# A change to a kernel

A Trainium2 kernel in raw Bass. Each change is traced through the code before it is run; then its result is given, and at the end why.

## The inputs

The reference program's inputs, by name, type and shape:

~~~text
x: float32 [2, 512, 128]
ctx_768: float32 [2, 154, 96]
L0_attn_W_zf: float32 [128, 64]
L0_attn_b_zf: float32 [64]
L0_attn_W_hf: float32 [128, 64]
L0_attn_b_hf: float32 [64]
L0_attn_W_zs: float32 [128, 64]
L0_attn_b_zs: float32 [64]
L0_attn_W_hs: float32 [128, 64]
L0_attn_b_hs: float32 [64]
L0_attn_W_g: float32 [128, 128]
L0_attn_b_g: float32 [128]
L0_xattn_Wq: float32 [128, 512]
L0_xattn_Wk: float32 [96, 512]
L0_xattn_Wv: float32 [96, 512]
L0_xattn_Wo: float32 [512, 128]
L0_xattn_bo: float32 [128]
L0_ffn_gate_w: float32 [128, 8]
L0_ffn_ew1: float32 [8, 128, 256]
L0_ffn_ew2: float32 [8, 128, 256]
L0_ffn_ew3: float32 [8, 256, 128]
L0_ffn_sw1: float32 [128, 256]
L0_ffn_sw2: float32 [128, 256]
L0_ffn_sw3: float32 [256, 128]
~~~

## The kernel

This version passes the check below. Parts that the changes do not touch are left out, as marked.

~~~python
# ... lines 1 to 3 stand in the diff
F32 = mybir.dt.float32
F32R = mybir.dt.float32r
BF16 = mybir.dt.bfloat16
U32 = mybir.dt.uint32
ALU = mybir.AluOpType
ACT = mybir.ActivationFunctionType
AX_X = mybir.AxisListType.X
P = 128
D = 128
BATCH, SEQ = 2, 512
TOK = BATCH * SEQ
TILES = TOK // P
TPB = SEQ // P
CH = 64
CTX, CL = 96, 154
CTX_ROWS = BATCH * CL
HEADS, DH = 8, 64
INNER = HEADS * DH
HL = HEADS * CL
NCH = (HL + P - 1) // P
HPU = 4
E, H = 8, 256
HC = H // P
UPE = BATCH * HC
UNITS = (E + 1) * UPE
EPS = 1e-5
CTX_CUT = 4
CTX_TILE = CTX_ROWS // CTX_CUT
GROUPS = [(0, 4), (4, 4), (8, NCH - 8)]
def rows_of(c):
    return min(P, HL - c * P)
def f32(ap):
    return ap.bitcast(F32)
def split_product(nc, dst, lhs, rhs, start=True, stop=True, **kw):
    nc.tensor.matmul(dst, lhs[0], rhs[0], start=start, stop=False, **kw)
    nc.tensor.matmul(dst, lhs[0], rhs[1], start=False, stop=False, **kw)
    return nc.tensor.matmul(dst, lhs[1], rhs[0], start=False, stop=stop, **kw)
def decoder_block(nc, x, ctx_in, w_zf, b_zf, w_hf, b_hf, w_zs, b_zs, w_hs, b_hs, w_g, b_g,
                  w_q, w_k, w_v, w_o, b_o, w_gate, ew1, ew2, ew3, sw1, sw2, sw3, scratch, out):
    with ExitStack() as ctx:
        def sb(name, shape, dt=F32):
            return ctx.enter_context(nc.sbuf_tensor(name, shape, dt))
        def sem(name):
            return ctx.enter_context(nc.semaphore(name))
# ... lines 48 to 53 stand in the diff
        xn = sb("xn", [P, TILES, D])
        stats = sb("stats", [P, TILES, 6])
# ... lines 56 to 58 left out
        xnT = sb("xnT", [P, TOK])
        x_hi, x_lo = sb("x_hi", [P, TOK], F32R), sb("x_lo", [P, TOK], F32R)
        wz, wh, wg = sb("wz", [P, P]), sb("wh", [P, P]), sb("wg", [P, P])
        bz, bh, bg = sb("bz", [P, 1]), sb("bh", [P, 1]), sb("bg", [P, 1])
        zT, decayT, driveT = sb("zT", [P, TOK]), sb("decayT", [P, TOK]), sb("driveT", [P, TOK])
        hT, gateT, yT = sb("hT", [P, TOK]), sb("gateT", [P, TOK]), sb("yT", [P, TOK])
        ctx_rows = sb("ctx_rows", [CTX_TILE, CTX_CUT, CTX])
        ctxT_hi, ctxT_lo = sb("ctxT_hi", [CTX, CTX_ROWS], F32R), sb("ctxT_lo", [CTX, CTX_ROWS], F32R)
        wq, wk, wv = sb("wq", [P, INNER]), sb("wk", [CTX, INNER]), sb("wv", [CTX, INNER])
        wk_hi, wk_lo = sb("wk_hi", [CTX, INNER], F32R), sb("wk_lo", [CTX, INNER], F32R)
        wv_hi, wv_lo = sb("wv_hi", [CTX, INNER], F32R), sb("wv_lo", [CTX, INNER], F32R)
        wo = sb("wo", [P, 4, D])
        wqT = sb("wqT", [P, 4, D])
        kT, vT = sb("kT", [P, 4, CTX_ROWS]), sb("vT", [P, 4, CTX_ROWS])
        A_hi, A_lo = sb("A_hi", [P, BATCH, HEADS, CL], F32R), sb("A_lo", [P, BATCH, HEADS, CL], F32R)
        UT = sb("UT", [P, BATCH, HEADS, CL])
        U = sb("U", [P, BATCH, NCH, D])
        bo_rows = sb("bo_rows", [P, D])
# ... lines 77 to 81 left out
        gate_w = sb("gate_w", [P, E])
# ... lines 83 to 86 left out
        gap = sb("gap", [P, TILES])
        second = sb("second", [P, TILES])
        norm1, p1, p2 = sb("norm1", [P, TILES]), sb("p1", [P, TILES]), sb("p2", [P, TILES])
        mask1, mask2 = sb("mask1", [P, E, TILES]), sb("mask2", [P, E, TILES])
        w_tok = sb("w_tok", [P, E, TILES])
        w_rows = sb("w_rows", [E * TILES, P])
        share = [sb(f"share{p}", [P, TOK]) for p in range(2)]
        w_raw = [sb(f"w_raw{p}", [P, 3 * H]) for p in range(2)]
        w_hi = [sb(f"w_hi{p}", [P, 3 * H], F32R) for p in range(2)]
        w_lo = [sb(f"w_lo{p}", [P, 3 * H], F32R) for p in range(2)]
        sil, prod = sb("sil", [P, 2, 512]), sb("prod", [P, 2, 512])
# ... lines 98 to 104 stand in the diff
        wk_in, wv_in, wq_in, wo_in = (sem(n) for n in ("wk_in", "wv_in", "wq_in", "wo_in"))
        consts = sem("consts")
        dve_step = sem("dve_step")
        var_ready, rstd_ready, xn_ready = sem("var_ready"), sem("rstd_ready"), sem("xn_ready")
        xt_mm, xt_evac = sem("xt_mm"), sem("xt_evac")
        z_mm, hh_mm, z_ready, scan_ready = (sem(n) for n in ("z_mm", "hh_mm", "z_ready", "scan_ready"))
        gate_mm, gate_ready, y_ready, ytok_mm, x1_ready = (
            sem(n) for n in ("gate_mm", "gate_ready", "y_ready", "ytok_mm", "x1_ready"))
        prep_mm, prep_evac, prep_lo = sem("prep_mm"), sem("prep_evac"), sem("prep_lo")
        wkv_hi, wkv_lo, gw_split, first_hi, first_lo = (
# ... lines 115 to 120 stand in the diff
        pt_mm, pt0_evac, pt_evac, pv_mm, x2_ready = (
            sem(n) for n in ("pt_mm", "pt0_evac", "pt_evac", "pv_mm", "x2_ready"))
        xt3_mm, xt3_hi, xt3_lo = (sem(n) for n in ("xt3_mm", "xt3_hi", "xt3_lo"))
        logit_mm, logit_read, gap_ready, second_ready = (
            sem(n) for n in ("logit_mm", "logit_read", "gap_ready", "second_ready"))
        w_tok_ready, w_mm, w_rows_ready, w_stored = (
            sem(n) for n in ("w_tok_ready", "w_mm", "w_rows_ready", "w_stored"))
        share_in = [sem(f"share_in{p}") for p in range(2)]
        ew_in = [sem(f"ew_in{p}") for p in range(2)]
        h1_mm, h2_mm, o_mm, sil_ready, prod_ready, hid_ready = (
            sem(n) for n in ("h1_mm", "h2_mm", "o_mm", "sil_ready", "prod_ready", "hid_ready"))
        moe_evac, fin_mm, out_ready, stored = (
            sem(n) for n in ("moe_evac", "fin_mm", "out_ready", "stored"))
        x_view = x.rearrange("b (t p) d -> b p t d", p=P)
        out_view = out.rearrange("b (t p) d -> b p t d", p=P)
        col = lambda v: v.rearrange("(n a) -> n a", a=1)
        row = lambda v: v.rearrange("(a n) -> a n", a=1)
        block = ctx.enter_context(nc.Block())
        @block.sync
        def _(sp):
# ... lines 141 to 145 left out
            def load_share(p, e):
                sp.dma_start(share[p][:], scratch[bass.ds(e, 1), :].broadcast_to([P, TOK])).then_inc(share_in[p], 16)
            for b in range(BATCH):
                sp.dma_start(x_tok[:, b * TPB:(b + 1) * TPB, :], x_view[b]).then_inc(x_in[b], 16)
            sp.dma_start(wz[:, 0:CH], w_zf).then_inc(wzh_in, 16)
# ... lines 151 to 159 stand in the diff
            sp.wait_ge(w_rows_ready, 1)
            sp.dma_start(scratch.rearrange("e (t p) -> (e t) p", p=P), w_rows[:]).then_inc(w_stored, 16)
            sp.wait_ge(w_stored, 16)
            load_share(1, 0)
            load_share(0, 1)
            with sp.Fori(0, 2) as i:
                for j in range(2):
                    n = 2 * i + (4 + j)
                    sp.wait_ge(w_split_lo, 6 * i + (3 + 3 * j))
                    load_expert(j, ew1[n - 1], ew2[n - 1], ew3[n - 1])
                    sp.wait_ge(hid_ready, 8 * i + (8 + 4 * j))
                    load_share(1 - j, n - 2)
            sp.wait_ge(w_split_lo, 15)
            load_expert(0, ew1[E - 1], ew2[E - 1], ew3[E - 1])
            for n in (E - 1, E):
                sp.wait_ge(hid_ready, UPE * (n - 1))
# ... lines 176 to 201 stand in the diff
                                        ALU.pow).then_inc(rstd_ready, 1)
            def low_half(n, dst, src, hi):
                pool.wait_ge(wkv_hi, n + 1)
                nc.gpsimd.tensor_tensor(dst, src, f32(hi), ALU.subtract).then_inc(wkv_lo, 1)
            rsqrt(0, 0, TPB)
            low_half(0, wk_lo[:], wk[:], wk_hi[:])
            rsqrt(1, TPB, TILES)
            low_half(1, wv_lo[:], wv[:], wv_hi[:])
            pool.wait_ge(gw_in, 16)
# ... lines 211 to 223 stand in the diff
                view = probs[:, t % 3, hh * HPU:(hh + 1) * HPU, :]
                nc.gpsimd.tensor_tensor(view, view, inv_sum[:, s, :].unsqueeze(2).broadcast_to([P, HPU, CL]),
                                        ALU.mult).then_inc(pn_ready, 1)
            normalise(0, 0)
            pool.wait_ge(bo_in, 16)
# ... lines 229 to 233 left out
            for t in range(TILES + 2):
# ... lines 235 to 238 left out
                if t + 2 < TILES:
                    normalise(t + 2, 0)
            def weigh(u, k, par, least):
                n = k // HC
# ... lines 243 to 256 stand in the diff
                    for k in range(UPE):
                        weigh(8 * i + (UPE * (2 - par) + k), k, par, UPE)
        @block.scalar
        def _(act):
# ... lines 261 to 270 stand in the diff
                act.wait_ge(prep_mm, r + 1)
                copy(dst, src, scale).then_inc(prep_evac, 1)
            def prep_kv(r, kv):
                prep(r, kv[:, (r - 1) % 4, :], bank[r % 4][:, 0:CTX_ROWS])
            def prep_merged(r, dst):
                prep(r, dst[:, :, (r - 10) % HEADS, :],
# ... lines 277 to 323 stand in the diff
                if t >= 3:
                    act.wait_ge(pt_mm, 3 * (t - 2))
                for q in range(HPU):
                    ins = nc.scalar.activation(probs[:, t % 3, hh * HPU + q, :],
                                               bank[2 * hh + q // 2][:, (q % 2) * CL:(q % 2 + 1) * CL], ACT.Exp,
                                               bias=neg_max[:, s, q:q + 1], accum_out=row_sum[:, s, q:q + 1])
                ins.then_inc(exp_done, 1)
# ... lines 331 to 337 stand in the diff
                        copy(U[:, b, 8, :], src[:, 0:D])
                        copy(U[0:rows_of(9), b, 9, :], src[0:rows_of(9), D:2 * D]).then_inc(u_evac, 1)
            def evac_pt(t):
                act.wait_ge(pt_mm, 3 * t + 1)
# ... lines 342 to 367 stand in the diff
                    act.wait_ge(prod_ready, u - 1)
                nc.scalar.activation(sil[:, k % 2, :], bank[k % 2][:], ACT.Silu).then_inc(sil_ready, 1)
            def high_half(u, k, least):
                act.wait_ge(hid_ready, u + 1)
                if least >= 4:
                    act.wait_ge(o_mm, u - 3)
                copy(hid_hi[:, k, :], hidden[:, k % 2, :]).then_inc(hi_ready, 1)
# ... lines 375 to 382 left out
            def stages(n, par, first, last, uses=None):
                for k in range(UPE):
                    u = UPE * n + k
                    least = k if first else UPE + k
                    silu(u, k, least)
                    if k >= 1 and not first and not last:
                        split_next(n, k, 1 - par, uses)
                    if least >= 1:
                        high_half(u - 1, (k - 1) % UPE, least - 1)
            stages(0, 0, True, False)
            with act.Fori(0, E // 2 - 1) as i:
                stages(2 * i + 1, 1, False, False, 48 * i + 96)
# ... lines 395 to 404 stand in the diff
            def step(ins):
                steps[0] += 1
                ins.then_inc(dve_step, 1)
            def settle():
                dve.wait_ge(dve_step, steps[0])
# ... lines 410 to 418 left out
            def normalise(n, t0, t1):
                dve.wait_ge(rstd_ready, n + 1)
                for t in range(t0, t1):
                    ins = nc.vector.tensor_scalar(xn[:, t, :], x_tok[:, t, :], moments[:, t, 0:1],
                                                  rstd[:, t:t + 1], ALU.subtract, ALU.mult)
                ins.then_inc(xn_ready, 1)
            def half(b):
                return slice(b * SEQ, (b + 1) * SEQ)
# ... lines 427 to 443 stand in the diff
                                             ALU.mult, ALU.add).then_inc(scan_ready, 1)
            def gated(b):
                dve.wait_ge(gate_ready, b + 1)
                dve.wait_ge(scan_ready, b + 1)
                nc.vector.tensor_tensor(yT[:, half(b)], gateT[:, half(b)], hT[:, half(b)],
                                        ALU.mult).then_inc(y_ready, 1)
            def residual1(b):
# ... lines 451 to 457 stand in the diff
                dve.wait_ge(prep_evac, 10 + h + 1)
                nc.vector.tensor_tensor(A_lo[:, :, h, :],
                                        bank[(10 + h) % 4][:, 0:CTX_ROWS].rearrange("p (b l) -> p b l", b=BATCH),
# ... lines 461 to 483 stand in the diff
                for j in range(2):
                    ins = nc.vector.tensor_reduce(neg_max[:, s, 2 * j:2 * j + 2],
                                                  bank[2 * hh + j][:, 0:2 * CL].rearrange("p (h l) -> p h l", l=CL),
                                                  AX_X, ALU.max, negate=True)
                ins.then_inc(max_ready, 1)
# ... lines 489 to 492 left out
            def evac_pt(t, g):
                c0, n = GROUPS[g]
                dve.wait_ge(pt_mm, 3 * t + g + 1)
                if g == 1 and t >= 2:
                    dve.wait_ge(pv_mm, t - 1)
                src = bank[5]
                if g == 1:
                    nc.vector.tensor_copy(probsT[:, t % 2, c0:c0 + n, :],
                                          src[:].rearrange("p (c d) -> p c d", d=P)).then_inc(pt_evac, 1)
                else:
                    nc.vector.tensor_copy(probsT[:, t % 2, 8, :], src[:, 0:P])
                    nc.vector.tensor_copy(probsT[0:rows_of(9), t % 2, 9, :],
                                          src[0:rows_of(9), P:2 * P]).then_inc(pt_evac, 1)
            def residual2(t):
                dve.wait_ge(pv_mm, t + 1)
                nc.vector.tensor_tensor(x_tok[:, t, :], x_tok[:, t, :], bank[6 + t % 2][:, 0:D],
# ... lines 509 to 516 stand in the diff
            def top2(t):
                dve.wait_ge(logit_mm, t + 1)
                nc.vector.tensor_copy(logits[:, t, :], bank[6 + t % 2][:, D:D + E]).then_inc(logit_read, 1)
                dve.wait_ge(logit_read, t + 1)
                step(nc.vector.max(top_v[:, t, :], logits[:, t, :]))
                settle()
# ... lines 523 to 558 stand in the diff
            dve.wait_ge(second_ready, 1)
            step(nc.vector.tensor_scalar(norm1[:], second[:], 1.0, None, ALU.add))
            settle()
            step(nc.vector.reciprocal(p1[:], norm1[:]))
            settle()
            step(nc.vector.tensor_tensor(p2[:], second[:], p1[:], ALU.mult))
            step(nc.vector.tensor_tensor(mask1[:], mask1[:], p1[:].unsqueeze(1).broadcast_to([P, E, TILES]), ALU.mult))
            settle()
            step(nc.vector.tensor_tensor(mask2[:], mask2[:], p2[:].unsqueeze(1).broadcast_to([P, E, TILES]), ALU.mult))
            settle()
            nc.vector.tensor_tensor(w_tok[:], mask1[:], mask2[:], ALU.add).then_inc(w_tok_ready, 1)
            dve.wait_ge(w_mm, 1)
            nc.vector.tensor_copy(w_rows[:], bank[4][0:E * TILES, 0:P]).then_inc(w_rows_ready, 1)
            def gated_up(u, k, least):
                dve.wait_ge(sil_ready, u + 1)
                dve.wait_ge(h2_mm, u + 1)
                if least >= 2:
                    dve.wait_ge(hid_ready, u - 1)
                nc.vector.tensor_tensor(prod[:, k % 2, :], sil[:, k % 2, :], bank[2 + k % 2][:],
                                        ALU.mult).then_inc(prod_ready, 1)
            def low_half(u, k):
                dve.wait_ge(hi_ready, u + 1)
                nc.vector.tensor_tensor(hid_lo[:, k, :], hidden[:, k % 2, :], f32(hid_hi[:, k, :]),
                                        ALU.subtract).then_inc(lo_ready, 1)
            def split_next(n, k, par):
                dve.wait_ge(w_split_hi, 3 * n + (k - 3))
                part = slice((k - 1) * H, k * H)
                nc.vector.tensor_tensor(w_lo[par][:, part], w_raw[par][:, part], f32(w_hi[par][:, part]),
                                        ALU.subtract).then_inc(w_split_lo, 1)
            def stages(n, par, first, last):
                for k in range(UPE):
                    u = UPE * n + k
                    least = k if first else UPE + k
                    gated_up(u, k, least)
                    if least >= 1:
                        low_half(u - 1, (k - 1) % UPE)
                    if k >= 1 and not first and not last:
                        split_next(n, k, 1 - par)
            stages(0, 0, True, False)
            with dve.Fori(0, E // 2 - 1) as i:
                stages(2 * i + 1, 1, False, False)
# ... lines 600 to 614 stand in the diff
                if r >= 4:
                    pe.wait_ge(prep_evac, r - 3)
                if r == 4:
                    pe.wait_ge(prep_lo, 1)
                if 14 <= r < 22:
                    pe.wait_ge(prep_lo, r - 12)
            def project_ctx(r, hi, lo):
                c = slice((r - 1) % 4 * P, ((r - 1) % 4 + 1) * P)
                prep_wait(r)
                split_product(nc, bank[r % 4][:, 0:CTX_ROWS], (hi[:, c], lo[:, c]),
                              (ctxT_hi[:], ctxT_lo[:])).then_inc(prep_mm, 1)
            def merge(r, w, kv):
                h = (r - 10) % HEADS
                prep_wait(r)
                rows = slice((h % 2) * DH, (h % 2 + 1) * DH)
                nc.tensor.matmul(bank[r % 4][:, 0:CTX_ROWS], w[rows, h // 2, :], kv[rows, h // 2, :],
# ... lines 631 to 666 stand in the diff
                for g, (c0, n) in enumerate(GROUPS):
# ... lines 668 to 680 stand in the diff
                ins = turn(bank[0][0:CTX, c * CTX_TILE:(c + 1) * CTX_TILE], ctx_rows[:, c, :], CTX_TILE)
            ins.then_inc(prep_mm, 1)
            turn_tiles(0, 0)
# ... lines 684 to 721 stand in the diff
                    pe.wait_ge(exp_done, s - 1)
                elif hh == 0:
                    pe.wait_ge(prep_evac, 26)
                    pe.wait_ge(prep_lo, 9)
                if t % TPB == 0 and hh == 0:
                    pe.wait_ge(x_lo_ready, 1 + t // TPB)
                cols = slice(t * P, (t + 1) * P)
                for j in range(2):
                    h0 = hh * HPU + 2 * j
                    rhs = [a[:, t // TPB, h0:h0 + 2, :].rearrange("p h l -> p (h l)") for a in (A_hi, A_lo)]
                    ins = split_product(nc, bank[2 * hh + j][:, 0:2 * CL], (x_hi[:, cols], x_lo[:, cols]), rhs)
                ins.then_inc(s_mm, 1)
# ... lines 734 to 747 stand in the diff
                    pe.wait_ge(pt_evac, 2 * t + 1)
                c0, n = GROUPS[g]
                flat = probs[:, t % 3, :, :].rearrange("p h l -> p (h l)")
                for c in range(c0, c0 + n):
                    m = rows_of(c)
                    ins = turn(bank[4 if g == 0 else 5][0:m, (c - c0) * P:(c - c0) * P + P],
# ... lines 754 to 797 left out
            def down(u, k, par):
                n, c = k // HC, k % HC
                part = slice(2 * H + c * P, 2 * H + (c + 1) * P)
                pe.wait_ge(lo_ready, u + 1)
                split_product(nc, bank[6 + n][:], (w_hi[par][:, part], w_lo[par][:, part]),
                              (hid_hi[:, k, :], hid_lo[:, k, :]), start=False, stop=False,
                              skip_group_check=True).then_inc(o_mm, 1)
# ... lines 805 to 810 stand in the diff
            for t in range(TILES + 2):
# ... lines 812 to 835 left out
            turn(bank[4][0:E * TILES, 0:P], w_tok[:].rearrange("p e t -> p (e t)")).then_inc(w_mm, 1)
            pe.wait_ge(logit_read, TILES)
            for n in range(BATCH):
                nc.tensor.matmul(bank[6 + n][:], zeros[:, 0:P], zeros[:], start=True, stop=False,
                                 skip_group_check=True)
# ... lines 841 to 867 stand in the diff
        "L0_ffn_ew2", "L0_ffn_ew3", "L0_ffn_sw1", "L0_ffn_sw2", "L0_ffn_sw3"]
def kernel(**inputs):
    import numpy as _np
# ... lines 871 to 883 left out
~~~

## The check

Each version is built for the chip and then run in the instruction-level simulator with its race detector on. The run must end, and the outputs must be finite and agree with the reference within bounds. A version can fail by a data race, a semaphore race, a deadlock, NaN or inf, wrong values, a read of memory that it has not written, or a refusal by the build. The simulator fills memory that was never written with NaN and refuses most reads of bytes that still belong to an earlier tile.

## Change 1, to the kernel above

~~~diff
--- before.py
+++ after.py
@@ -1,3 +1,4 @@
+import math
 from contextlib import ExitStack
 import concourse.bass as bass
 from concourse import mybir
@@ -48,6 +49,7 @@
         bank = [ctx.enter_context(nc.psum_tensor(f"bank{i}", [P, 512], F32)) for i in range(8)]
         ident = sb("ident", [P, P])
         minus_half = sb("minus_half", [P, TILES])
+        euler = sb("euler", [P, TILES])
         zeros = sb("zeros", [1, 512], BF16)
         expert_ids = sb("expert_ids", [P, E])
         x_tok = sb("x_tok", [P, TILES, D])
@@ -98,7 +100,7 @@
         hidden = sb("hidden", [P, 2, 512])
         hid_hi, hid_lo = sb("hid_hi", [P, UPE, 512], F32R), sb("hid_lo", [P, UPE, 512], F32R)
         moeT = sb("moeT", [P, TOK])
-        out_tok = sb("out_tok", [P, TILES, D])
+        z_bank, h_bank = (bank[6], bank[4]), (bank[7], bank[5])
         x_in = [sem(f"x_in{b}") for b in range(BATCH)]
         wzh_in, wg_in, bias_in, ctx_in_s, bo_in, gw_in = (
             sem(n) for n in ("wzh_in", "wg_in", "bias_in", "ctx_in", "bo_in", "gw_in"))
@@ -115,6 +117,7 @@
             sem(n) for n in ("wkv_hi", "wkv_lo", "gw_split", "first_hi", "first_lo"))
         u_mm, u_evac, x_lo_ready, bo_added, w_split_hi, w_split_lo = (
             sem(n) for n in ("u_mm", "u_evac", "x_lo_ready", "bo_added", "w_split_hi", "w_split_lo"))
+        ones_ready = sem("ones_ready")
         hi_ready, lo_ready = sem("hi_ready"), sem("lo_ready")
         s_mm, max_ready, exp_done, inv_ready, pn_ready = (
             sem(n) for n in ("s_mm", "max_ready", "exp_done", "inv_ready", "pn_ready"))
@@ -151,9 +154,18 @@
             sp.dma_start(wz[:, CH:P], w_zs).then_inc(wzh_in, 16)
             sp.dma_start(wh[:, 0:CH], w_hf).then_inc(wzh_in, 16)
             sp.dma_start(wh[:, CH:P], w_hs).then_inc(wzh_in, 16)
+            sp.dma_start(bz[0:CH, :], col(b_zf)).then_inc(bias_in, 16)
+            sp.dma_start(bz[CH:P, :], col(b_zs)).then_inc(bias_in, 16)
+            sp.dma_start(bh[0:CH, :], col(b_hf)).then_inc(bias_in, 16)
+            sp.dma_start(bh[CH:P, :], col(b_hs)).then_inc(bias_in, 16)
+            sp.dma_start(bg[:], col(b_g)).then_inc(bias_in, 16)
             sp.dma_start(wg[:], w_g).then_inc(wg_in, 16)
+            sp.dma_start(wq[:], w_q).then_inc(wq_in, 16)
+            sp.dma_start(wo[:], w_o.rearrange("(c p) n -> p c n", p=P)).then_inc(wo_in, 16)
+            sp.dma_start(gate_w[:], w_gate).then_inc(gw_in, 16)
             load_expert(0, sw1, sw2, sw3)
             load_expert(1, ew1[0], ew2[0], ew3[0])
+            sp.dma_start(bo_rows[:], row(b_o).broadcast_to([P, D])).then_inc(bo_in, 16)
             for n in (2, 3):
                 sp.wait_ge(first_lo, n - 1)
                 load_expert(n % 2, ew1[n - 1], ew2[n - 1], ew3[n - 1])
@@ -176,26 +188,20 @@
                 load_share(n % 2, n - 1)
             for b in range(BATCH):
                 sp.wait_ge(out_ready, b + 1)
-                sp.dma_start(out_view[b], out_tok[:, b * TPB:(b + 1) * TPB, :]).then_inc(stored, 16)
+                sp.dma_start(out_view[b], x_tok[:, b * TPB:(b + 1) * TPB, :]).then_inc(stored, 16)
             sp.wait_ge(stored, 16 * BATCH)
         @block.gpsimd
         def _(pool):
             nc.gpsimd.memset(ident[:], 0.0).then_inc(consts, 1)
             nc.gpsimd.memset(minus_half[:], -0.5).then_inc(consts, 1)
+            nc.gpsimd.memset(euler[:], math.e).then_inc(consts, 1)
             nc.gpsimd.iota(expert_ids[:], pattern=[[1, E]], base=0, channel_multiplier=0,
                            allow_small_or_imprecise_dtypes=True).then_inc(consts, 1)
             nc.gpsimd.memset(zeros[:], 0.0).then_inc(consts, 1)
-            pool.wait_ge(consts, 4)
+            pool.wait_ge(consts, 5)
             nc.gpsimd.affine_select(out=ident[:], in_=ident[:], compare_op=ALU.not_equal, fill=1.0,
                                     base=0, pattern=[[-1, P]], channel_multiplier=1).then_inc(consts, 1)
-            pool.dma_start(bz[0:CH, :], col(b_zf)).then_inc(bias_in, 16)
-            pool.dma_start(bz[CH:P, :], col(b_zs)).then_inc(bias_in, 16)
-            pool.dma_start(bh[0:CH, :], col(b_hf)).then_inc(bias_in, 16)
-            pool.dma_start(bh[CH:P, :], col(b_hs)).then_inc(bias_in, 16)
-            pool.dma_start(bg[:], col(b_g)).then_inc(bias_in, 16)
-            pool.dma_start(gate_w[:], w_gate).then_inc(gw_in, 16)
-            pool.dma_start(bo_rows[:], row(b_o).broadcast_to([P, D])).then_inc(bo_in, 16)
-            pool.wait_ge(consts, 5)
+            pool.wait_ge(consts, 6)
             def rsqrt(n, t0, t1):
                 pool.wait_ge(var_ready, n + 1)
                 nc.gpsimd.tensor_tensor(rstd[:, t0:t1], var_eps[:, t0:t1], minus_half[:, t0:t1],
@@ -211,13 +217,16 @@
             nc.gpsimd.tensor_copy(gw_hi[:], gate_w[:]).then_inc(gw_split, 1)
             pool.wait_ge(gw_split, 1)
             nc.gpsimd.tensor_tensor(gw_lo[:], gate_w[:], f32(gw_hi[:]), ALU.subtract).then_inc(gw_split, 1)
-            for p in range(2):
+            nc.gpsimd.memset(share[0][:], 1.0).then_inc(ones_ready, 1)
+            def split_first(p):
                 pool.wait_ge(ew_in[p], 48)
                 nc.gpsimd.tensor_copy(w_hi[p][:], w_raw[p][:]).then_inc(first_hi, 1)
                 pool.wait_ge(first_hi, p + 1)
                 nc.gpsimd.tensor_tensor(w_lo[p][:], w_raw[p][:], f32(w_hi[p][:]), ALU.subtract).then_inc(first_lo, 1)
+            split_first(0)
             rsqrt(2, 0, TPB)
             rsqrt(3, TPB, TILES)
+            split_first(1)
             def normalise(t, hh):
                 s = 2 * t + hh
                 pool.wait_ge(inv_ready, s + 1)
@@ -243,14 +252,16 @@
                 pool.wait_ge(prod_ready, u + 1)
                 if least >= 2:
                     pool.wait_ge(lo_ready, u - 1)
-                if par is None:
-                    ins = nc.gpsimd.tensor_copy(hidden[:, k % 2, :], prod[:, k % 2, :])
-                else:
-                    ins = nc.gpsimd.tensor_tensor(hidden[:, k % 2, :], prod[:, k % 2, :],
-                                                  share[par][:, n * SEQ:(n + 1) * SEQ], ALU.mult)
-                ins.then_inc(hid_ready, 1)
+                nc.gpsimd.tensor_tensor(hidden[:, k % 2, :], prod[:, k % 2, :],
+                                        share[par][:, n * SEQ:(n + 1) * SEQ], ALU.mult).then_inc(hid_ready, 1)
+            def second_power():
+                pool.wait_ge(gap_ready, 1)
+                nc.gpsimd.tensor_tensor(second[:], euler[:], gap[:], ALU.pow).then_inc(second_ready, 1)
+            pool.wait_ge(ones_ready, 1)
             for k in range(UPE):
-                weigh(k, k, None, k)
+                weigh(k, k, 0, k)
+                if k == 0:
+                    second_power()
             with pool.Fori(0, E // 2) as i:
                 for par in (1, 0):
                     pool.wait_ge(share_in[par], 16 * i + 16)
@@ -261,10 +272,8 @@
             act.dma_start(ctx_rows[:], ctx_in.rearrange("b l c -> (b l) c").rearrange("(c p) n -> p c n", p=CTX_TILE)
                           ).then_inc(ctx_in_s, 16)
             act.dma_start(wk[:], w_k).then_inc(wk_in, 16)
+            act.preload_act_table(ACT.Sigmoid)
             act.dma_start(wv[:], w_v).then_inc(wv_in, 16)
-            act.dma_start(wq[:], w_q).then_inc(wq_in, 16)
-            act.dma_start(wo[:], w_o.rearrange("(c p) n -> p c n", p=P)).then_inc(wo_in, 16)
-            act.preload_act_table(ACT.Sigmoid)
             def copy(dst, src, scale=1.0):
                 return nc.scalar.activation(dst, src, ACT.Copy, scale=scale)
             def prep(r, dst, src, scale=1.0):
@@ -277,47 +286,43 @@
                      bank[r % 4][:, 0:CTX_ROWS].rearrange("p (b l) -> p b l", b=BATCH))
             def forget_gate(b):
                 act.wait_ge(z_mm, b + 1)
-                nc.scalar.activation(zT[:, b * SEQ:(b + 1) * SEQ], bank[6][:], ACT.Sigmoid,
+                nc.scalar.activation(zT[:, b * SEQ:(b + 1) * SEQ], z_bank[b][:], ACT.Sigmoid,
                                      bias=bz[:, 0:1]).then_inc(z_ready, 1)
             def out_gate(b):
                 act.wait_ge(gate_mm, b + 1)
-                nc.scalar.activation(gateT[:, b * SEQ:(b + 1) * SEQ], bank[6][:], ACT.Sigmoid,
+                nc.scalar.activation(gateT[:, b * SEQ:(b + 1) * SEQ], z_bank[b][:], ACT.Sigmoid,
                                      bias=bg[:, 0:1]).then_inc(gate_ready, 1)
             def evac_xt(n, b, dst):
                 act.wait_ge(xt_mm, n + 1)
-                copy(dst[:, b * SEQ:(b + 1) * SEQ], bank[4 + b][:]).then_inc(xt_evac, 1)
+                src = bank[4 + b] if n < 2 else z_bank[b]
+                copy(dst[:, b * SEQ:(b + 1) * SEQ], src[:]).then_inc(xt_evac, 1)
             act.wait_ge(wk_in, 16)
             copy(wk_hi[:], wk[:]).then_inc(wkv_hi, 1)
             prep(0, ctxT_hi[:], bank[0][0:CTX, 0:CTX_ROWS])
+            evac_xt(0, 0, xnT)
+            prep_kv(1, kT)
+            evac_xt(1, 1, xnT)
             act.wait_ge(wv_in, 16)
             copy(wv_hi[:], wv[:]).then_inc(wkv_hi, 1)
-            evac_xt(0, 0, xnT)
-            prep_kv(1, kT)
-            prep_kv(2, kT)
-            evac_xt(1, 1, xnT)
             act.wait_ge(bias_in, 80)
             forget_gate(0)
+            prep_kv(2, kT)
+            forget_gate(1)
             prep_kv(3, kT)
             prep_kv(4, kT)
-            forget_gate(1)
-            for r in range(5, 9):
-                prep_kv(r, vT)
-            prep(9, wqT[:].rearrange("p c d -> p (c d)"), bank[1][:], scale=DH ** -0.5)
-            prep_merged(10, A_hi)
-            prep_merged(11, A_hi)
             out_gate(0)
-            for r in range(12, 15):
-                prep_merged(r, A_hi)
+            prep_kv(5, vT)
+            prep_kv(6, vT)
             out_gate(1)
             act.preload_act_table(ACT.Exp)
-            for r in range(15, 18):
+            prep_kv(7, vT)
+            prep_kv(8, vT)
+            prep(9, wqT[:].rearrange("p c d -> p (c d)"), bank[1][:], scale=DH ** -0.5)
+            for r in range(10, 18):
                 prep_merged(r, A_hi)
-            for r in range(18, 22):
+            evac_xt(2, 0, x_hi)
+            for r in range(18, 26):
                 prep_merged(r, UT)
-            evac_xt(2, 0, x_hi)
-            for r in range(22, 26):
-                prep_merged(r, UT)
-            evac_xt(3, 1, x_hi)
             def exps(t, hh):
                 s = 2 * t + hh
                 act.wait_ge(max_ready, s + 1)
@@ -331,7 +336,7 @@
             def evac_u(b):
                 for g, (c0, n) in enumerate(GROUPS):
                     act.wait_ge(u_mm, 3 * b + g + 1)
-                    src = bank[6 + (3 * b + g) % 2]
+                    src = h_bank[(3 * b + g) % 2]
                     if g < 2:
                         copy(U[:, b, c0:c0 + n, :], src[:].rearrange("p (c d) -> p c d", d=D)).then_inc(u_evac, 1)
                     else:
@@ -342,26 +347,19 @@
                 if t >= 2:
                     act.wait_ge(pv_mm, t - 1)
                 copy(probsT[:, t % 2, 0:4, :], bank[4][:].rearrange("p (c d) -> p c d", d=P)).then_inc(pt0_evac, 1)
-            def high_half3(t):
-                act.wait_ge(xt3_mm, t + 1)
-                copy(x_hi[:, t * P:(t + 1) * P], bank[4 + (t == TILES - 1)][:, 0:P]).then_inc(xt3_hi, 1)
             exps(0, 0)
             exps(0, 1)
             evac_u(0)
+            evac_xt(3, 1, x_hi)
             exps(1, 0)
             evac_u(1)
             exps(1, 1)
-            for t in range(TILES + 2):
-                if t < TILES:
-                    evac_pt(t)
+            for t in range(TILES):
+                evac_pt(t)
                 if t + 2 < TILES:
                     exps(t + 2, 0)
-                if t >= 2:
-                    high_half3(t - 2)
-                if t + 2 < TILES:
                     exps(t + 2, 1)
-            act.wait_ge(gap_ready, 1)
-            nc.scalar.activation(second[:], gap[:], ACT.Exp).then_inc(second_ready, 1)
+            act.preload_act_table(ACT.Silu)
             def silu(u, k, least):
                 act.wait_ge(h1_mm, u + 1)
                 if least >= 2:
@@ -395,10 +393,12 @@
                 stages(2 * i + 2, 0, False, False, 48 * i + 96)
             stages(E - 1, 1, False, False, 48 * (E // 2 + 1))
             stages(E, 0, False, True)
-            high_half(UNITS - 1, UPE - 1, UNITS - 1)
-            for b in range(BATCH):
+            def evac_moe(b):
                 act.wait_ge(o_mm, UNITS - 2 + 2 * b)
                 copy(moeT[:, b * SEQ:(b + 1) * SEQ], bank[6 + b][:]).then_inc(moe_evac, 1)
+            evac_moe(0)
+            high_half(UNITS - 1, UPE - 1, UNITS - 1)
+            evac_moe(1)
         @block.vector
         def _(dve):
             steps = [0]
@@ -427,17 +427,17 @@
             for b in range(BATCH):
                 dve.wait_ge(x_in[b], 16)
                 moments_of(b * TPB, (b + 1) * TPB)
-                normalise(b, b * TPB, (b + 1) * TPB)
-                if b == 0:
-                    dve.wait_ge(prep_evac, 1)
-                    nc.vector.tensor_tensor(ctxT_lo[:], bank[0][0:CTX, 0:CTX_ROWS], f32(ctxT_hi[:]),
-                                            ALU.subtract).then_inc(prep_lo, 1)
+            normalise(0, 0, TPB)
+            dve.wait_ge(prep_evac, 1)
+            nc.vector.tensor_tensor(ctxT_lo[:], bank[0][0:CTX, 0:CTX_ROWS], f32(ctxT_hi[:]),
+                                    ALU.subtract).then_inc(prep_lo, 1)
+            normalise(1, TPB, TILES)
             dve.wait_ge(bias_in, 80)
             for b in range(BATCH):
                 dve.wait_ge(z_ready, b + 1)
                 step(nc.vector.tensor_scalar(decayT[:, half(b)], zT[:, half(b)], -1.0, 1.0, ALU.mult, ALU.add))
                 dve.wait_ge(hh_mm, b + 1)
-                step(nc.vector.scalar_tensor_tensor(driveT[:, half(b)], bank[7][:], bh[:, 0:1], zT[:, half(b)],
+                step(nc.vector.scalar_tensor_tensor(driveT[:, half(b)], h_bank[b][:], bh[:, 0:1], zT[:, half(b)],
                                                     ALU.add, ALU.mult))
                 settle()
                 nc.vector.tensor_tensor_scan(hT[:, half(b)], decayT[:, half(b)], driveT[:, half(b)], 0.0,
@@ -451,7 +451,7 @@
                 tiles = slice(b * TPB, (b + 1) * TPB)
                 dve.wait_ge(ytok_mm, b + 1)
                 nc.vector.tensor_tensor(x_tok[:, tiles, :], x_tok[:, tiles, :],
-                                        bank[7][:].rearrange("p (t d) -> p t d", d=D), ALU.add).then_inc(x1_ready, 1)
+                                        h_bank[b][:].rearrange("p (t d) -> p t d", d=D), ALU.add).then_inc(x1_ready, 1)
                 dve.wait_ge(x1_ready, b + 1)
                 moments_of(b * TPB, (b + 1) * TPB)
             def low_half_a(h):
@@ -461,23 +461,17 @@
                                         f32(A_hi[:, :, h, :]), ALU.subtract).then_inc(prep_lo, 1)
             def low_half_x(b):
                 dve.wait_ge(xt_evac, 2 + b + 1)
-                nc.vector.tensor_tensor(x_lo[:, half(b)], bank[4 + b][:], f32(x_hi[:, half(b)]),
+                nc.vector.tensor_tensor(x_lo[:, half(b)], z_bank[b][:], f32(x_hi[:, half(b)]),
                                         ALU.subtract).then_inc(x_lo_ready, 1)
             gated(0)
-            for h in range(3):
-                low_half_a(h)
+            gated(1)
             residual1(0)
-            gated(1)
             normalise(2, 0, TPB)
-            for h in range(3, 5):
-                low_half_a(h)
             residual1(1)
-            low_half_a(5)
             normalise(3, TPB, TILES)
-            for h in range(6, HEADS):
+            for h in range(HEADS):
                 low_half_a(h)
             low_half_x(0)
-            low_half_x(1)
             def row_max(t, hh):
                 s = 2 * t + hh
                 dve.wait_ge(s_mm, s + 1)
@@ -509,8 +503,10 @@
                                         ALU.add).then_inc(x2_ready, 1)
                 dve.wait_ge(x2_ready, t + 1)
                 moments_of(t, t + 1)
-            def low_half3(t):
+            def split_xt3(t):
                 cols = slice(t * P, (t + 1) * P)
+                dve.wait_ge(xt3_mm, t + 1)
+                nc.vector.tensor_copy(x_hi[:, cols], bank[4 + (t == TILES - 1)][:, 0:P]).then_inc(xt3_hi, 1)
                 dve.wait_ge(xt3_hi, t + 1)
                 nc.vector.tensor_tensor(x_lo[:, cols], bank[4 + (t == TILES - 1)][:, 0:P], f32(x_hi[:, cols]),
                                         ALU.subtract).then_inc(xt3_lo, 1)
@@ -523,36 +519,37 @@
                 step(nc.vector.max_index(top_i[:, t, :], top_v[:, t, :], logits[:, t, :]))
             row_max(0, 0)
             row_max(0, 1)
+            low_half_x(1)
             inverse(0, 0)
             row_max(1, 0)
             inverse(0, 1)
             row_max(1, 1)
             inverse(1, 0)
             dve.wait_ge(bo_added, 1)
-            for t in range(TILES + 3):
+            for t in range(TILES + 2):
+                if t < TILES:
+                    evac_pt(t, 1)
                 if t + 1 < TILES:
                     inverse(t + 1, 1)
+                if t + 2 < TILES:
+                    row_max(t + 2, 0)
                 if 2 <= t < TILES + 2:
                     normalise(2 * BATCH + t - 2, t - 2, t - 1)
-                if t >= 3:
-                    top2(t - 3)
-                if t < TILES:
-                    evac_pt(t, 1)
-                if t + 2 < TILES:
-                    row_max(t + 2, 0)
                 if t < TILES:
                     evac_pt(t, 2)
                 if 2 <= t < TILES + 2:
-                    low_half3(t - 2)
+                    split_xt3(t - 2)
                 if t + 2 < TILES:
                     row_max(t + 2, 1)
                     inverse(t + 2, 0)
                 if 1 <= t <= TILES:
                     residual2(t - 1)
+                if 2 <= t < TILES + 2:
+                    top2(t - 2)
             settle()
             nc.vector.tensor_tensor(gap[:], top_v[:, :, 1], top_v[:, :, 0], ALU.subtract).then_inc(gap_ready, 1)
             ids = expert_ids[:].unsqueeze(2).broadcast_to([P, E, TILES])
-            dve.wait_ge(consts, 5)
+            dve.wait_ge(consts, 6)
             for mask, place in ((mask1, 0), (mask2, 1)):
                 step(nc.vector.tensor_tensor(mask[:], ids, top_i[:, :, place].unsqueeze(1).broadcast_to([P, E, TILES]),
                                              ALU.is_equal))
@@ -600,15 +597,17 @@
                 stages(2 * i + 2, 0, False, False)
             stages(E - 1, 1, False, False)
             stages(E, 0, False, True)
-            low_half(UNITS - 1, UPE - 1)
-            for b in range(BATCH):
+            def residual3(b):
                 tiles = slice(b * TPB, (b + 1) * TPB)
                 dve.wait_ge(fin_mm, b + 1)
-                nc.vector.tensor_tensor(out_tok[:, tiles, :], x_tok[:, tiles, :],
+                nc.vector.tensor_tensor(x_tok[:, tiles, :], x_tok[:, tiles, :],
                                         bank[4 + b][:].rearrange("p (t d) -> p t d", d=D), ALU.add).then_inc(out_ready, 1)
+            low_half(UNITS - 1, UPE - 1)
+            residual3(0)
+            residual3(1)
         @block.tensor
         def _(pe):
-            pe.wait_ge(consts, 5)
+            pe.wait_ge(consts, 6)
             def turn(dst, src, n=P):
                 return nc.tensor.transpose(dst, src, ident[0:n, 0:n])
             def prep_wait(r):
@@ -631,36 +630,30 @@
                                  start=True, stop=True).then_inc(prep_mm, 1)
             def turn_tiles(n, b):
                 pe.wait_ge(xn_ready, n + 1)
+                if n >= 2:
+                    pe.wait_ge(gate_ready, b + 1)
+                dst = bank[4 + b] if n < 2 else z_bank[b]
                 for t in range(TPB):
-                    ins = turn(bank[4 + b][:, t * P:(t + 1) * P], xn[:, b * TPB + t, :])
+                    ins = turn(dst[:, t * P:(t + 1) * P], xn[:, b * TPB + t, :])
                 ins.then_inc(xt_mm, 1)
             def gate_inputs(b):
                 cols = slice(b * SEQ, (b + 1) * SEQ)
                 pe.wait_ge(wzh_in, 64)
                 pe.wait_ge(xt_evac, b + 1)
-                if b:
-                    pe.wait_ge(z_ready, b)
-                nc.tensor.matmul(bank[6][:], wz[:], xnT[:, cols], start=True, stop=True).then_inc(z_mm, 1)
-                if b:
-                    pe.wait_ge(scan_ready, b)
-                nc.tensor.matmul(bank[7][:], wh[:], xnT[:, cols], start=True, stop=True).then_inc(hh_mm, 1)
+                nc.tensor.matmul(z_bank[b][:], wz[:], xnT[:, cols], start=True, stop=True).then_inc(z_mm, 1)
+                nc.tensor.matmul(h_bank[b][:], wh[:], xnT[:, cols], start=True, stop=True).then_inc(hh_mm, 1)
             def out_gate(b):
                 if b == 0:
                     pe.wait_ge(wg_in, 16)
-                    pe.wait_ge(z_ready, 2)
-                else:
-                    pe.wait_ge(gate_ready, 1)
+                pe.wait_ge(z_ready, b + 1)
                 pe.wait_ge(scan_ready, b + 1)
-                nc.tensor.matmul(bank[6][:], wg[:], hT[:, b * SEQ:(b + 1) * SEQ],
+                nc.tensor.matmul(z_bank[b][:], wg[:], hT[:, b * SEQ:(b + 1) * SEQ],
                                  start=True, stop=True).then_inc(gate_mm, 1)
             def turn_y(b):
                 pe.wait_ge(y_ready, b + 1)
-                if b == 0:
-                    pe.wait_ge(scan_ready, 2)
-                else:
-                    pe.wait_ge(x1_ready, 1)
+                pe.wait_ge(scan_ready, b + 1)
                 for t in range(TPB):
-                    ins = turn(bank[7][:, t * P:(t + 1) * P], yT[:, b * SEQ + t * P:b * SEQ + (t + 1) * P])
+                    ins = turn(h_bank[b][:, t * P:(t + 1) * P], yT[:, b * SEQ + t * P:b * SEQ + (t + 1) * P])
                 ins.then_inc(ytok_mm, 1)
             def turn_u(b):
                 flat = UT[:, b, :, :].rearrange("p h l -> p (h l)")
@@ -668,13 +661,12 @@
                     q = 3 * b + g
                     if q == 0:
                         pe.wait_ge(prep_evac, 26)
-                        pe.wait_ge(gate_ready, 2)
                         pe.wait_ge(x1_ready, 2)
                     if q >= 2:
                         pe.wait_ge(u_evac, q - 1)
                     for c in range(c0, c0 + n):
                         m = rows_of(c)
-                        ins = turn(bank[6 + q % 2][0:m, (c - c0) * P:(c - c0) * P + P], flat[:, c * P:c * P + m])
+                        ins = turn(h_bank[q % 2][0:m, (c - c0) * P:(c - c0) * P + P], flat[:, c * P:c * P + m])
                     ins.then_inc(u_mm, 1)
             pe.wait_ge(ctx_in_s, 16)
             for c in range(CTX_CUT):
@@ -684,38 +676,33 @@
             pe.wait_ge(wkv_lo, 1)
             pe.wait_ge(prep_lo, 1)
             project_ctx(1, wk_hi, wk_lo)
-            project_ctx(2, wk_hi, wk_lo)
             turn_tiles(1, 1)
             gate_inputs(0)
+            project_ctx(2, wk_hi, wk_lo)
+            gate_inputs(1)
             project_ctx(3, wk_hi, wk_lo)
             project_ctx(4, wk_hi, wk_lo)
-            gate_inputs(1)
+            out_gate(0)
             pe.wait_ge(wkv_lo, 2)
-            for r in range(5, 9):
-                project_ctx(r, wv_hi, wv_lo)
+            project_ctx(5, wv_hi, wv_lo)
+            project_ctx(6, wv_hi, wv_lo)
+            out_gate(1)
+            project_ctx(7, wv_hi, wv_lo)
+            project_ctx(8, wv_hi, wv_lo)
+            turn_y(0)
             pe.wait_ge(wq_in, 16)
             prep_wait(9)
             for c in range(4):
                 ins = turn(bank[1][:, c * P:(c + 1) * P], wq[:, c * P:(c + 1) * P])
             ins.then_inc(prep_mm, 1)
+            turn_y(1)
             pe.wait_ge(prep_evac, 10)
-            merge(10, wqT, kT)
-            merge(11, wqT, kT)
-            out_gate(0)
-            for r in range(12, 15):
+            for r in range(10, 18):
                 merge(r, wqT, kT)
-            turn_y(0)
-            out_gate(1)
-            for r in range(15, 18):
-                merge(r, wqT, kT)
-            turn_y(1)
+            turn_tiles(2, 0)
             pe.wait_ge(wo_in, 16)
-            for r in range(18, 22):
+            for r in range(18, 26):
                 merge(r, wo, vT)
-            turn_tiles(2, 0)
-            for r in range(22, 26):
-                merge(r, wo, vT)
-            turn_tiles(3, 1)
             def scores(t, hh):
                 s = 2 * t + hh
                 if t >= 1:
@@ -734,14 +721,15 @@
             def turn_probs(t, g):
                 if g == 0:
                     pe.wait_ge(pn_ready, 2 * t + 2)
+                    if t == 0:
+                        pe.wait_ge(x_lo_ready, 2)
                     if t >= 1:
                         pe.wait_ge(pt0_evac, t)
                     if t >= 3:
-                        pe.wait_ge(xt3_hi, t - 2)
                         pe.wait_ge(xt3_lo, t - 2)
                 if g == 1:
                     if t == 0:
-                        pe.wait_ge(x_lo_ready, 2)
+                        pe.wait_ge(u_evac, 6)
                     else:
                         pe.wait_ge(pt_evac, 2 * t)
                 if g == 2:
@@ -805,6 +793,7 @@
             scores(0, 0)
             scores(0, 1)
             turn_u(0)
+            turn_tiles(3, 1)
             scores(1, 0)
             turn_u(1)
             scores(1, 1)
@@ -841,27 +830,31 @@
             up(2, 2, 0, 2)
             up(3, 3, 0, 3)
             down(0, 0, 0)
-            def stages(n, par):
+            def stages(n, par, thirds):
                 for k in range(UPE):
                     u = UPE * n + k
+                    if k == 0 and thirds is not None:
+                        pe.wait_ge(w_split_lo, thirds + 2)
                     up(u, k, par, UPE)
+                    if k == 3 and thirds is not None:
+                        pe.wait_ge(w_split_lo, thirds + 3)
                     down(u - 3, (k - 3) % UPE, par if k == 3 else 1 - par)
+            stages(1, 1, None)
             with pe.Fori(0, E // 2 - 1) as i:
-                stages(2 * i + 1, 1)
-                pe.wait_ge(w_split_lo, 6 * i + 3)
-                stages(2 * i + 2, 0)
-                pe.wait_ge(w_split_lo, 6 * i + 6)
-            stages(E - 1, 1)
-            pe.wait_ge(w_split_lo, 3 * (E - 1))
-            stages(E, 0)
-            for u in range(UNITS - 3, UNITS):
-                down(u, u % UPE, E % 2)
-            pe.wait_ge(w_rows_ready, 1)
-            for b in range(BATCH):
+                stages(2 * i + 2, 0, 6 * i)
+                stages(2 * i + 3, 1, 6 * i + 3)
+            stages(E, 0, 3 * (E - 2))
+            def turn_moe(b):
                 pe.wait_ge(moe_evac, b + 1)
                 for t in range(TPB):
                     ins = turn(bank[4 + b][:, t * P:(t + 1) * P], moeT[:, b * SEQ + t * P:b * SEQ + (t + 1) * P])
                 ins.then_inc(fin_mm, 1)
+            down(UNITS - 3, 1, 0)
+            down(UNITS - 2, 2, 0)
+            pe.wait_ge(w_rows_ready, 1)
+            turn_moe(0)
+            down(UNITS - 1, 3, 0)
+            turn_moe(1)
 _INS = ["x", "ctx_768", "L0_attn_W_zf", "L0_attn_b_zf", "L0_attn_W_hf", "L0_attn_b_hf", "L0_attn_W_zs",
         "L0_attn_b_zs", "L0_attn_W_hs", "L0_attn_b_hs", "L0_attn_W_g", "L0_attn_b_g", "L0_xattn_Wq",
         "L0_xattn_Wk", "L0_xattn_Wv", "L0_xattn_Wo", "L0_xattn_bo", "L0_ffn_gate_w", "L0_ffn_ew1",
~~~

### Trace

1. The hunks in order.
- Imports: `math` is added.
- Buffers: `euler` [P, TILES] is new, `out_tok` goes, and `z_bank, h_bank = (bank[6], bank[4]), (bank[7], bank[5])` makes z_bank = 6, 4 and h_bank = 7, 5.
- Semaphore `ones_ready` is new.
- SP: takes over the bias, wq, wo, gate and bo loads. The final store reads `x_tok`.
- Pool: `euler` memset, consts 4→5 and 5→6, DMAs removed, `share[0]` filled with ones, `split_first`, `weigh` always multiplies by a share, and `second_power` runs after weigh 0.
- ACT: order of projections, gates and merges changes. `evac_xt` uses z_bank, `evac_u` uses h_bank, `high_half3` and the Exp for `second` are removed, and `evac_moe` is new.
- DVE: order of moments, gates, `low_half_a` and `low_half_x` changes. `split_xt3` and `top2` move, and `residual3` writes `x_tok`.
- PE: banks and waits for gates, turns and u. The split waits move inside `stages`, and the tail changes.

2. consts. Can a wait be met early? Four increments come from ident, minus_half, iota and zeros, and `euler` makes a fifth. `pool.wait_ge(consts, 5)` precedes `affine_select`, which brings the count to 6. PE and DVE wait for 6, so `ident` is complete before the first transpose.

3. Gate banks. gate_inputs(0) writes banks 6 and 7, where nothing earlier in the printed code lies. gate_inputs(1) writes banks 4 and 5, which held the first transposes; `pe.wait_ge(xt_evac, b + 1)` with b = 1 asks for both evacuations. out_gate(b) rewrites z_bank[b] after z_ready b+1. turn_y(b) rewrites h_bank[b] after scan_ready b+1, and the drive that read that bank is settled before the scan. These reuses are ordered.

4. Later reuse of those banks. turn_tiles(2,0) writes bank 6 after gate_ready 1. turn_tiles(3,1) writes bank 4 after gate_ready 2. turn_u uses 7 and 5 after `pe.wait_ge(x1_ready, 2)`. turn_probs(0,0) writes bank 4 after x_lo_ready 2, that is after `low_half_x(1)` has read it. turn_probs(0,1) writes bank 5 after u_evac 6. The PV waits for banks 6 and 7 are in lines left out.

5. Does the new early order lock up?
- DVE runs both `moments_of` calls, then normalise(0), which needs rsqrt(0) on Pool.
- ACT evacuates transpose 1 before `wv_hi`. That transpose needs xn_ready 2, hence rsqrt(1), which Pool issues before `low_half(1, ...)`, the one that waits for wkv_hi 2. No cycle there.
- Merge 14 waits for prep_lo 2. DVE reaches low_half_a(0) after residual1(1), which needs turn_y(1); PE issues that before merge 10. That closes as well.

6. DMA moves. Each moved load keeps its semaphore and count: bias_in still gets five times 16, and `dve.wait_ge(bias_in, 80)` stands. SP's first wait, first_lo 1, comes after all of the moved loads.

7. The attention loop. `split_xt3` copies `x_hi` from PSUM, waits xt3_hi, subtracts and raises xt3_lo. PE's dropped xt3_hi wait is covered, since xt3_lo t-2 follows xt3_hi t-2. top2 runs at the end of trip t for t-2; PE's logits order is left out. For t = 9, top2(7) is the last, and `settle()` then precedes gap_ready.

8. second_ready: who raises it, and when? ACT's Exp that raised it is deleted. The only printed increment is now in `second_power`: `nc.gpsimd.tensor_tensor(second[:], euler[:], gap[:], ALU.pow).then_inc(second_ready, 1)`. `pow` as a GpSimd tensor_tensor is the form `rsqrt` already uses. `euler` is written before consts 5, `gap` is waited for, and all operands are in SBUF. The operation itself raises no suspicion, so its place on Pool's queue is what remains.

9. Pool's order at that place is `pool.wait_ge(ones_ready, 1)`, then the loop with k = 0: `weigh(0, 0, 0, 0)`, and only then `second_power()`. weigh(0) starts with `pool.wait_ge(prod_ready, u + 1)`, so prod_ready must reach 1 before Pool gets to the pow. That wait is unconditional; only the next one, on lo_ready, depends on `least`.

10. Who raises prod_ready to 1? The printed increment is in DVE's `gated_up`, called from DVE's `stages`, first by `stages(0, 0, True, False)`. On DVE's queue this follows `dve.wait_ge(second_ready, 1)`, the norm1, p1, p2 and mask work, the w_tok addition, `dve.wait_ge(w_mm, 1)` and the w_rows copy. No DVE call of `gated_up` is printed before that wait.

11. So, with real values: DVE stands at second_ready ≥ 1 with second_ready = 0 and prod_ready = 0. Pool stands in weigh(0) at prod_ready ≥ 1. Each needs the increment that lies behind the other's wait. The Trainium skill's overview states that each engine has its own instruction stream and the engines synchronize only through semaphores, so neither stream can pass its wait. Could an omitted line break this? The two stretches, Pool's weigh loop and DVE from `dve.wait_ge(second_ready, 1)` to `stages`, are printed in full, so an early increment would have to hide in an earlier omitted helper, which nothing printed suggests. Everyone else follows: SP waits for w_rows_ready, PE lacks w_tok, and ACT's later silu(2) needs prod_ready 1.

12. share[0], a place behind the lock. Pool reads the ones in weigh 0 to 3, while SP's `load_share(0, 1)` waits only for w_rows_ready and w_stored. With second_ready behind weigh 0, only that one weigh would be ordered before the DMA; 1 to 3 would not. This would be a race, but SP never gets past `sp.wait_ge(w_rows_ready, 1)`, so the DMA is not issued.

13. The tail, briefly. PE's split waits are 6i+2 and 6i+3 for the even expert, then 6i+5 and 6i+6. Tile 2 of the expert's weights holds the down part, and down begins at k = 3 after the third split. `evac_moe(0)` waits for o_mm UNITS-2, which PE reaches after down(UNITS-3). `residual3` updates `x_tok` in place, and the store waits for out_ready. None of this is reached.

14. Weighing. The early banks, consts and DMAs close on the printed lines. The cycle between Pool's prod_ready and DVE's second_ready is met on every schedule, ahead of the share[0] race, which lies beyond it. An earlier race in omitted lines is the remaining doubt. The forecast is a deadlock at the start of the expert phase.

Verdict before the run: it deadlocks (chance of passing: 2 in 100).

### Result

The version deadlocked.

~~~text
DeadlockException: Deadlock detected!
simulate(): machine quiescent with 16 timeline(s) still parked — deadlock:
  core 0 I-1112: parked on SemWait { wait: SyncWait { sync_type: semaphore, id: 161, ant_name: Some("second_ready"), wait_mode: sem_ge_imm, wait_value: Some(1), wait_reg: None }, receive_overhead_ns: 7 }
  core 0 I-1905: parked on SemWait { wait: SyncWait { sync_type: semaphore, id: 162, ant_name: Some("w_tok_ready"), wait_mode: sem_ge_imm, wait_value: Some(1), wait_reg: None }, receive_overhead_ns: 12 }
  core 0 I-245: parked on SemWait { wait: SyncWait { sync_type: semaphore, id: 174, ant_name: Some("prod_ready"), wait_mode: sem_ge_imm, wait_value: Some(1), wait_reg: None }, receive_overhead_ns: 35 }
[cut]
~~~

## Trying a fix

Steps 9 to 11 found it: the message, cut after three waits, parks I-1112 at `second_ready` 1 and I-245 at `prod_ready` 1; I-1905 at `w_tok_ready` 1 follows. The pow must precede every `weigh`. Step 12's race then needs `hid_ready` at UPE before `load_share(0, 1)`.

~~~diff
--- before.py
+++ after.py
@@ -174,4 +174,5 @@
             sp.wait_ge(w_stored, 16)
             load_share(1, 0)
+            sp.wait_ge(hid_ready, UPE)
             load_share(0, 1)
             with sp.Fori(0, 2) as i:
@@ -258,9 +259,8 @@
                 pool.wait_ge(gap_ready, 1)
                 nc.gpsimd.tensor_tensor(second[:], euler[:], gap[:], ALU.pow).then_inc(second_ready, 1)
+            second_power()
             pool.wait_ge(ones_ready, 1)
             for k in range(UPE):
                 weigh(k, k, 0, k)
-                if k == 0:
-                    second_power()
             with pool.Fori(0, E // 2) as i:
                 for par in (1, 0):
~~~

`gap_ready` needs nothing behind the pow on Pool's queue, so `second_ready` rises and the expert phase opens. The new SP wait needs only weighs 0 to 3, which use the preset ones and weights already loaded; `load_share(1, 0)` stays ahead of it, so unit 4 is fed. The next `hid_ready` wait asks for 8. The reordered split waits and the tail, never reached before, are the remaining risk; their printed counts close. Chance of passing: 87 in 100.

The patched version passed the check.

The run bears out that the cycle is gone and that the tail the forecast feared closes; the version was not run on a chip. The patch cures the fault. It gives up the pow's place behind weigh 0, and `load_share(0, 1)` no longer starts while weighs 0 to 3 may still read `share[0]`. Both hunks ran together, so no run shows alone that the SP wait was needed.

## Why change 1 failed

A producer moved to another queue inherits every wait ahead of it, here the one that opens `weigh`. In the passing kernel ACT raised second_ready, after `act.wait_ge(gap_ready, 1)` and before any silu, so nothing there depended on prod_ready.

The rule comes from the code's queue order and the Trainium skill's overview. Its page on debugging hangs names unsatisfiable waits as a cause, so a chip would hang too.

The trace in hindsight. The forecast was right, and steps 9 to 11 decided it. Step 11's remark on silu(2) is true; the `high_half` of unit 0, queued ahead of it on ACT, already waits for hid_ready 1, which weigh 0 raises. Recounts hold: consts 6, five times 16 = 80, merge 14 waiting for prep_lo 2, split waits 6i+2, 6i+3, 6i+5, 6i+6.

Step 11 leaned on a guess that no omitted helper raises either semaphore early; the result settles that. Step 12's race on `share[0]` was not reached in the failing version. With the pow ahead of the weighs none of them would be ordered before the DMA; the patched version orders all four by `sp.wait_ge(hid_ready, UPE)` before `load_share(0, 1)`. Before the change the shared expert copied `prod` and read no share, so this load needed no such wait. Steps 4 and 7 left PE waits on omitted lines.

To carry over. When a change moves the producer of a semaphore to another engine's queue, list the waits ahead of its new place and check that none needs an increment that stands behind the consumer's wait.
